# Per-slot store semaphores for the DRAM spread ring, and the last tower layer run uniformly inside the hardware loop

A Trainium2 kernel in raw Bass, reviewed for correctness before it was run.

## The reference

~~~python
import numpy as np
import jax
import jax.numpy as jnp
def _softmax(x, axis=-1):
    return jax.nn.softmax(x, axis=axis)
def _gelu(x):
    return jax.nn.gelu(x, approximate=True)
def _silu(x):
    return jax.nn.silu(x)
def _sigmoid(x):
    return jax.nn.sigmoid(x)
def _layernorm(x, axis=-1, eps=1e-05):
    m = jnp.mean(x, axis=axis, keepdims=True)
    v = jnp.var(x, axis=axis, keepdims=True)
    return (x - m) / jnp.sqrt(v + eps)
def _scatter_add(tgt, idx, src, axis=0):
    return tgt.at[idx].add(src)
def _segment_sum(src, seg, n):
    return jax.ops.segment_sum(src, seg, n)
kernel_name = 'mk_dlrm_tower_d1_rec_r8_d70751'
def setup_inputs(seed: int=0):
    np.random.seed(seed)
    _w = jnp.asarray
    def _rec_inputs():
        import jax
        import jax.numpy as jnp
        _tk = jax.random.key(seed)
        dense_ctx = jax.random.normal(jax.random.fold_in(_tk, 190), (1024, 16), jnp.float32)
        ids = jnp.stack([jax.random.randint(jax.random.fold_in(_tk, 200 + f), (1024,), 0, v, jnp.int32) for f, v in enumerate([1250, 12500, 125000, 1000, 125000, 1250, 125000, 1250, 125000, 1000, 125000, 1250, 125000, 125000, 1250, 1250, 125000, 1000, 125000, 1000, 12500, 1000, 1000, 125000, 1250, 125000, 125000, 12500, 1250, 1000, 1250, 125000, 125000, 1250, 1250, 1000, 12500, 12500, 1250])], axis=1)
        tbl_0 = 0.05 * jax.random.normal(jax.random.fold_in(_tk, 500 + 0), (1250, 16), jnp.float32)
        tbl_1 = 0.05 * jax.random.normal(jax.random.fold_in(_tk, 500 + 1), (12500, 16), jnp.float32)
        tbl_2 = 0.05 * jax.random.normal(jax.random.fold_in(_tk, 500 + 2), (125000, 16), jnp.float32)
        tbl_3 = 0.05 * jax.random.normal(jax.random.fold_in(_tk, 500 + 3), (1000, 16), jnp.float32)
        tbl_4 = 0.05 * jax.random.normal(jax.random.fold_in(_tk, 500 + 4), (125000, 16), jnp.float32)
        tbl_5 = 0.05 * jax.random.normal(jax.random.fold_in(_tk, 500 + 5), (1250, 16), jnp.float32)
        tbl_6 = 0.05 * jax.random.normal(jax.random.fold_in(_tk, 500 + 6), (125000, 16), jnp.float32)
        tbl_7 = 0.05 * jax.random.normal(jax.random.fold_in(_tk, 500 + 7), (1250, 16), jnp.float32)
        tbl_8 = 0.05 * jax.random.normal(jax.random.fold_in(_tk, 500 + 8), (125000, 16), jnp.float32)
        tbl_9 = 0.05 * jax.random.normal(jax.random.fold_in(_tk, 500 + 9), (1000, 16), jnp.float32)
        tbl_10 = 0.05 * jax.random.normal(jax.random.fold_in(_tk, 500 + 10), (125000, 16), jnp.float32)
        tbl_11 = 0.05 * jax.random.normal(jax.random.fold_in(_tk, 500 + 11), (1250, 16), jnp.float32)
        tbl_12 = 0.05 * jax.random.normal(jax.random.fold_in(_tk, 500 + 12), (125000, 16), jnp.float32)
        tbl_13 = 0.05 * jax.random.normal(jax.random.fold_in(_tk, 500 + 13), (125000, 16), jnp.float32)
        tbl_14 = 0.05 * jax.random.normal(jax.random.fold_in(_tk, 500 + 14), (1250, 16), jnp.float32)
        tbl_15 = 0.05 * jax.random.normal(jax.random.fold_in(_tk, 500 + 15), (1250, 16), jnp.float32)
        tbl_16 = 0.05 * jax.random.normal(jax.random.fold_in(_tk, 500 + 16), (125000, 16), jnp.float32)
        tbl_17 = 0.05 * jax.random.normal(jax.random.fold_in(_tk, 500 + 17), (1000, 16), jnp.float32)
        tbl_18 = 0.05 * jax.random.normal(jax.random.fold_in(_tk, 500 + 18), (125000, 16), jnp.float32)
        tbl_19 = 0.05 * jax.random.normal(jax.random.fold_in(_tk, 500 + 19), (1000, 16), jnp.float32)
        tbl_20 = 0.05 * jax.random.normal(jax.random.fold_in(_tk, 500 + 20), (12500, 16), jnp.float32)
        tbl_21 = 0.05 * jax.random.normal(jax.random.fold_in(_tk, 500 + 21), (1000, 16), jnp.float32)
        tbl_22 = 0.05 * jax.random.normal(jax.random.fold_in(_tk, 500 + 22), (1000, 16), jnp.float32)
        tbl_23 = 0.05 * jax.random.normal(jax.random.fold_in(_tk, 500 + 23), (125000, 16), jnp.float32)
        tbl_24 = 0.05 * jax.random.normal(jax.random.fold_in(_tk, 500 + 24), (1250, 16), jnp.float32)
        tbl_25 = 0.05 * jax.random.normal(jax.random.fold_in(_tk, 500 + 25), (125000, 16), jnp.float32)
        tbl_26 = 0.05 * jax.random.normal(jax.random.fold_in(_tk, 500 + 26), (125000, 16), jnp.float32)
        tbl_27 = 0.05 * jax.random.normal(jax.random.fold_in(_tk, 500 + 27), (12500, 16), jnp.float32)
        tbl_28 = 0.05 * jax.random.normal(jax.random.fold_in(_tk, 500 + 28), (1250, 16), jnp.float32)
        tbl_29 = 0.05 * jax.random.normal(jax.random.fold_in(_tk, 500 + 29), (1000, 16), jnp.float32)
        tbl_30 = 0.05 * jax.random.normal(jax.random.fold_in(_tk, 500 + 30), (1250, 16), jnp.float32)
        tbl_31 = 0.05 * jax.random.normal(jax.random.fold_in(_tk, 500 + 31), (125000, 16), jnp.float32)
        tbl_32 = 0.05 * jax.random.normal(jax.random.fold_in(_tk, 500 + 32), (125000, 16), jnp.float32)
        tbl_33 = 0.05 * jax.random.normal(jax.random.fold_in(_tk, 500 + 33), (1250, 16), jnp.float32)
        tbl_34 = 0.05 * jax.random.normal(jax.random.fold_in(_tk, 500 + 34), (1250, 16), jnp.float32)
        tbl_35 = 0.05 * jax.random.normal(jax.random.fold_in(_tk, 500 + 35), (1000, 16), jnp.float32)
        tbl_36 = 0.05 * jax.random.normal(jax.random.fold_in(_tk, 500 + 36), (12500, 16), jnp.float32)
        tbl_37 = 0.05 * jax.random.normal(jax.random.fold_in(_tk, 500 + 37), (12500, 16), jnp.float32)
        tbl_38 = 0.05 * jax.random.normal(jax.random.fold_in(_tk, 500 + 38), (1250, 16), jnp.float32)
        _rk = jax.random.fold_in(_tk, 7)
        W_top1 = 0.0693375 * jax.random.normal(jax.random.fold_in(_tk, 801), (208, 512), jnp.float32)
        W_top2 = 0.0441942 * jax.random.normal(jax.random.fold_in(_tk, 802), (512, 256), jnp.float32)
        W_top3 = 0.0625 * jax.random.normal(jax.random.fold_in(_tk, 803), (256, 1), jnp.float32)
        b_top1 = jnp.zeros((512,), jnp.float32)
        b_top2 = jnp.zeros((256,), jnp.float32)
        return (dense_ctx, ids, tbl_0, tbl_1, tbl_2, tbl_3, tbl_4, tbl_5, tbl_6, tbl_7, tbl_8, tbl_9, tbl_10, tbl_11, tbl_12, tbl_13, tbl_14, tbl_15, tbl_16, tbl_17, tbl_18, tbl_19, tbl_20, tbl_21, tbl_22, tbl_23, tbl_24, tbl_25, tbl_26, tbl_27, tbl_28, tbl_29, tbl_30, tbl_31, tbl_32, tbl_33, tbl_34, tbl_35, tbl_36, tbl_37, tbl_38, W_top1, b_top1, W_top2, b_top2, W_top3)
    dense_ctx, ids, tbl_0, tbl_1, tbl_2, tbl_3, tbl_4, tbl_5, tbl_6, tbl_7, tbl_8, tbl_9, tbl_10, tbl_11, tbl_12, tbl_13, tbl_14, tbl_15, tbl_16, tbl_17, tbl_18, tbl_19, tbl_20, tbl_21, tbl_22, tbl_23, tbl_24, tbl_25, tbl_26, tbl_27, tbl_28, tbl_29, tbl_30, tbl_31, tbl_32, tbl_33, tbl_34, tbl_35, tbl_36, tbl_37, tbl_38, W_top1, b_top1, W_top2, b_top2, W_top3 = _rec_inputs()
    def _L0_rec_setup():
        import jax, jax.numpy as jnp
        import numpy as np
        key = jax.random.key(seed)
        k1, k2, k3 = jax.random.split(key, 3)
        B, F0, D = (1024, 39, 16)
        L = 128
        hash_x = jax.random.normal(k1, (B, F0, D), dtype=jnp.float32)
        W0 = jax.random.normal(k2, (F0 * F0, L), dtype=jnp.float32) * 0.05
        W1 = jax.random.normal(k3, (F0 * (L // 2), L), dtype=jnp.float32) * 0.05
        return {'hash_x': hash_x, 'W0': W0, 'W1': W1}
    _L0_rec_all = _L0_rec_setup()
    _L0_rec_in = {k: v for k, v in _L0_rec_all.items() if k in ('W0', 'W1')}
    del _L0_rec_all
    return {'dense_ctx': dense_ctx, 'ids': ids, 'tbl_0': tbl_0, 'tbl_1': tbl_1, 'tbl_2': tbl_2, 'tbl_3': tbl_3, 'tbl_4': tbl_4, 'tbl_5': tbl_5, 'tbl_6': tbl_6, 'tbl_7': tbl_7, 'tbl_8': tbl_8, 'tbl_9': tbl_9, 'tbl_10': tbl_10, 'tbl_11': tbl_11, 'tbl_12': tbl_12, 'tbl_13': tbl_13, 'tbl_14': tbl_14, 'tbl_15': tbl_15, 'tbl_16': tbl_16, 'tbl_17': tbl_17, 'tbl_18': tbl_18, 'tbl_19': tbl_19, 'tbl_20': tbl_20, 'tbl_21': tbl_21, 'tbl_22': tbl_22, 'tbl_23': tbl_23, 'tbl_24': tbl_24, 'tbl_25': tbl_25, 'tbl_26': tbl_26, 'tbl_27': tbl_27, 'tbl_28': tbl_28, 'tbl_29': tbl_29, 'tbl_30': tbl_30, 'tbl_31': tbl_31, 'tbl_32': tbl_32, 'tbl_33': tbl_33, 'tbl_34': tbl_34, 'tbl_35': tbl_35, 'tbl_36': tbl_36, 'tbl_37': tbl_37, 'tbl_38': tbl_38, 'W_top1': W_top1, 'b_top1': b_top1, 'W_top2': W_top2, 'b_top2': b_top2, 'W_top3': W_top3, 'L0_rec_W0': _L0_rec_in['W0'], 'L0_rec_W1': _L0_rec_in['W1']}
def reference(dense_ctx, ids, tbl_0, tbl_1, tbl_2, tbl_3, tbl_4, tbl_5, tbl_6, tbl_7, tbl_8, tbl_9, tbl_10, tbl_11, tbl_12, tbl_13, tbl_14, tbl_15, tbl_16, tbl_17, tbl_18, tbl_19, tbl_20, tbl_21, tbl_22, tbl_23, tbl_24, tbl_25, tbl_26, tbl_27, tbl_28, tbl_29, tbl_30, tbl_31, tbl_32, tbl_33, tbl_34, tbl_35, tbl_36, tbl_37, tbl_38, W_top1, b_top1, W_top2, b_top2, W_top3, L0_rec_W0, L0_rec_W1):
    import jax
    import jax.numpy as jnp
    def _L0_rec_ref(hash_x, W0, W1):
        import jax, jax.numpy as jnp
        import numpy as np
        x0 = hash_x
        B, F0, D = x0.shape
        L = W0.shape[1]
        z0 = jnp.einsum('bid,bjd->bdij', x0, x0).reshape(B, D, F0 * F0)
        cur0 = jax.nn.relu(jnp.einsum('bdk,kl->bld', z0, W0))
        next_h, direct0 = jnp.split(cur0, 2, axis=1)
        Fk = next_h.shape[1]
        z1 = jnp.einsum('bid,bjd->bdij', x0, next_h).reshape(B, D, F0 * Fk)
        cur1 = jax.nn.relu(jnp.einsum('bdk,kl->bld', z1, W1))
        result = jnp.concatenate([direct0, cur1], axis=1)
        return jnp.sum(result, axis=-1)
    e = jnp.stack([tbl_0[ids[:, 0]], tbl_1[ids[:, 1]], tbl_2[ids[:, 2]], tbl_3[ids[:, 3]], tbl_4[ids[:, 4]], tbl_5[ids[:, 5]], tbl_6[ids[:, 6]], tbl_7[ids[:, 7]], tbl_8[ids[:, 8]], tbl_9[ids[:, 9]], tbl_10[ids[:, 10]], tbl_11[ids[:, 11]], tbl_12[ids[:, 12]], tbl_13[ids[:, 13]], tbl_14[ids[:, 14]], tbl_15[ids[:, 15]], tbl_16[ids[:, 16]], tbl_17[ids[:, 17]], tbl_18[ids[:, 18]], tbl_19[ids[:, 19]], tbl_20[ids[:, 20]], tbl_21[ids[:, 21]], tbl_22[ids[:, 22]], tbl_23[ids[:, 23]], tbl_24[ids[:, 24]], tbl_25[ids[:, 25]], tbl_26[ids[:, 26]], tbl_27[ids[:, 27]], tbl_28[ids[:, 28]], tbl_29[ids[:, 29]], tbl_30[ids[:, 30]], tbl_31[ids[:, 31]], tbl_32[ids[:, 32]], tbl_33[ids[:, 33]], tbl_34[ids[:, 34]], tbl_35[ids[:, 35]], tbl_36[ids[:, 36]], tbl_37[ids[:, 37]], tbl_38[ids[:, 38]]], axis=1)
    z = _L0_rec_ref(e, L0_rec_W0, L0_rec_W1)
    z = z.reshape(z.shape[0], -1)
    h = jnp.concatenate([z, dense_ctx], axis=1)
    h = jnp.maximum(h @ W_top1 + b_top1, 0.0)
    h = jnp.maximum(h @ W_top2 + b_top2, 0.0)
    y = h @ W_top3
    return y
_drawn_inputs = setup_inputs
def setup_inputs(seed=0):
    import zlib
    import numpy as np
    out = dict(_drawn_inputs(seed))
    spreads = {'b_top1': (0.0, 0.8), 'b_top2': (0.0, 0.449)}
    factors = {'tbl_0': 8.0,
     'tbl_1': 8.0,
     'tbl_2': 8.0,
     'tbl_3': 8.0,
     'tbl_4': 8.0,
     'tbl_5': 8.0,
     'tbl_6': 8.0,
     'tbl_7': 8.0,
     'tbl_8': 8.0,
     'tbl_9': 8.0,
     'tbl_10': 8.0,
     'tbl_11': 8.0,
     'tbl_12': 8.0,
     'tbl_13': 8.0,
     'tbl_14': 8.0,
     'tbl_15': 8.0,
     'tbl_16': 8.0,
     'tbl_17': 8.0,
     'tbl_18': 8.0,
     'tbl_19': 8.0,
     'tbl_20': 8.0,
     'tbl_21': 8.0,
     'tbl_22': 8.0,
     'tbl_23': 8.0,
     'tbl_24': 8.0,
     'tbl_25': 8.0,
     'tbl_26': 8.0,
     'tbl_27': 8.0,
     'tbl_28': 8.0,
     'tbl_29': 8.0,
     'tbl_30': 8.0,
     'tbl_31': 8.0,
     'tbl_32': 8.0,
     'tbl_33': 8.0,
     'tbl_34': 8.0,
     'tbl_35': 8.0,
     'tbl_36': 8.0,
     'tbl_37': 8.0,
     'tbl_38': 8.0,
     'L0_rec_W1': 8.0}
    for name, (base, spread) in spreads.items():
        noise = np.random.default_rng([zlib.crc32(name.encode()), seed]).standard_normal(out[name].shape)
        drawn = base * np.exp(spread * noise) if base else spread * noise
        out[name] = jnp.asarray(drawn.astype(out[name].dtype))
    for name, factor in factors.items():
        out[name] = (out[name] * factor).astype(out[name].dtype)
    return out
~~~

## The kernel before

This version failed with a semaphore race:

~~~text
SemaphoreRace: SP (I-75) waits for semaphore $111 x_stored >= 32, which can be met by SP (I-69) (incremented it to 16), SP (I-70) (incremented it to 32) and also by SP (I-72) (incremented it to 48), SP (I-73) (incremented it to 64): on hardware the wait may pass after either.
~~~

~~~python
from contextlib import ExitStack
import numpy as np
import concourse.bass as bass
from concourse import mybir
ALU = mybir.AluOpType
ACT = mybir.ActivationFunctionType
AX = mybir.AxisListType
F32 = mybir.dt.float32
F32R = mybir.dt.float32r
BF16 = mybir.dt.bfloat16
I32 = mybir.dt.int32
P = 128
BATCH, FIELDS, DIM, MAPS = 1024, 39, 16, 128
NEXT = MAPS // 2
DENSE, TOP1, TOP2 = 16, 512, 256
BLOCKS = BATCH // P
QUARTERS = 4
TILES = BLOCKS * QUARTERS
DT = DIM // QUARTERS
BANK = 512
COLS = DT * P
PAIR = 2
WIDE = PAIR * COLS
SHIFTS = FIELDS // 2 + 1
REP = 3
ROWS0 = REP * FIELDS
CH0 = -(-SHIFTS // REP)
CH1 = -(-FIELDS // 2)
PARTS = 3
SELS = CH0 + CH1
STEPS0 = -(-CH0 // PAIR)
STEPS1 = CH1 // PAIR
BLOCK_EVENTS = ("1D0110110110DT1", "1D01101M10110DT1", "1D01N10110110DT1", "1D0110110110DT1")
AHEAD = {"1": 0, "P": 0, "D": 0, "0": 2, "T": 3}
LAYER1 = "1PD"
TOWER = "MNY"
RING = 4
LOOK = 3
PE_LOW_LAG = 1
HEAD_EVENTS = [("T", 0), ("T", 1)] + [("0", 0)] * STEPS0 + [("0", 1)] * STEPS0 + [("T", 2)] + [("-", None)] * 4
TAIL_EVENTS = [("-", None)] * 6 + [(k, BLOCKS - 1) for k in TOWER]
SLOTS = 3
NBUF = 7
NSQ = 4
NKEPT = 4
STORE_LAG = 2
LEAD = 4
LOW_LAG = 1
RELU_LAG = 3
SUM_LAG = RELU_LAG + 2
GATHER_FIRST, FIRST_TABLES = 21, 30
GATHER_REST = 13
SPLIT_AT = 16
def plan():
    events, done = [], {}
    def add(kind, at):
        if kind in AHEAD and at >= TILES:
            return
        if kind in TOWER and at < 0:
            kind = "-"
        layer = "1" if kind in LAYER1 else kind
        n = done.get((layer, at), 0)
        done[layer, at] = n + 1
        events.append((kind, at, PAIR * n))
    for kind, tile in HEAD_EVENTS:
        add(kind, tile)
    for t in range(TILES):
        for kind in BLOCK_EVENTS[t % QUARTERS]:
            add(kind, t // QUARTERS - 1 if kind in TOWER else t + AHEAD[kind])
    for kind, b in TAIL_EVENTS:
        add(kind, b)
    return events
def spread_steps():
    found = set()
    for kinds in BLOCK_EVENTS:
        steps = [k for k in kinds if k in LAYER1]
        found |= {n for n, k in enumerate(steps) if k == "D"}
    return sorted(found)
def pairs():
    a = -np.ones((ROWS0, CH0), np.int64)
    b = -np.ones((ROWS0, CH0), np.int64)
    for s in range(SHIFTS):
        for f in range(FIELDS):
            g = (f + s) % FIELDS
            a[s % REP * FIELDS + f, s // REP] = f * FIELDS + g
            if s:
                b[s % REP * FIELDS + f, s // REP] = g * FIELDS + f
    return a, b
def selections():
    sel = np.zeros((PARTS, FIELDS, SELS, P), np.float32)
    for s in range(SHIFTS):
        for f in range(FIELDS):
            for g in (f, (f + s) % FIELDS):
                sel[:, g, s // REP, s % REP * FIELDS + f] = 1
    for f in range(FIELDS):
        sel[:, f, CH0 + f // 2, f % 2 * NEXT:f % 2 * NEXT + NEXT] = 1
    return sel.reshape(PARTS * FIELDS, SELS, P)
def own_squares():
    fold = np.zeros((ROWS0, CH0, FIELDS), np.float32)
    for s in range(SHIFTS):
        for f in range(FIELDS):
            for g in {f, (f + s) % FIELDS}:
                fold[s % REP * FIELDS + f, s // REP, g] = -1 if s else 2
    return fold
def build(nc, ids, tables, sel_in, fold_in, w0a_in, w0b_in, w1_in, dense_in, top1_in, b1_in, top2_in, b2_in,
          top3_in, eye_in, out):
    events = plan()
    n_ev = len(events)
    head = len(HEAD_EVENTS)
    per_block = sum(map(len, BLOCK_EVENTS))
    block_at = [head + per_block * b for b in range(BLOCKS)]
    KR = PARTS * FIELDS
    SPREAD = spread_steps()
    FIELDS_STEP = 2 * PAIR
    NF = FIELDS_STEP * len(SPREAD)
    counted = {"fills": "T01P" + TOWER, "slots": "T01P" + TOWER, "steps": "01PD", "copies": "T", "steps0": "0",
               "steps1": LAYER1, "kept": "PD", "low_v": "1", "low_p": "0PD"}
    upto = {}
    for name, kinds in counted.items():
        n, upto[name] = 0, []
        for kind, _, _ in events:
            n += kind in kinds
            upto[name].append(n)
    a_block = {name: to[block_at[2]] - to[block_at[1]] for name, to in upto.items()}
    assert not (a_block["slots"] % SLOTS or a_block["steps"] % NBUF or a_block["steps0"] % NSQ or a_block["kept"] % NKEPT)
    def through(name, e, i):
        return upto[name][e] + i * a_block[name]
    first, last = {}, {}
    for e, (kind, tile, c) in enumerate(events):
        layer = "1" if kind in LAYER1 else kind
        first.setdefault((layer, tile), e)
        last[layer, tile] = e
    def buf(e):
        return (upto["steps"][e] - 1) % NBUF
    def sq(e):
        return (upto["steps0"][e] - 1) % NSQ
    def kept(e):
        return (upto["kept"][e] - 1) % NKEPT
    def slot_of(e):
        return slot[(upto["slots"][e] - 1) % SLOTS]
    def user_before(e, name, back):
        n = upto[name][e] - back
        return None if n < 1 else upto[name].index(n)
    with ExitStack() as ctx:
        def sb(name, shape, dt=F32):
            return ctx.enter_context(nc.sbuf_tensor(name, shape, dt))
        def sem(name):
            return ctx.enter_context(nc.semaphore(name))
        ids_now = sb("ids_now", [P, FIELDS], I32)
        rows = sb("rows", [P, FIELDS * DIM])
        rows_kept = sb("rows_kept", [P, DIM, NF])
        xrows = sb("xrows", [NF, RING, COLS])
        rest = sb("rest", [P, DIM, FIELDS])
        parts = sb("parts", [P, DIM, PARTS, FIELDS], BF16)
        xparts = sb("xparts", [KR, RING, COLS], BF16)
        hid = sb("hid", [P, RING, COLS])
        maps = sb("maps", [P, 2, QUARTERS, COLS])
        squares = sb("squares", [P, NSQ, WIDE])
        products = sb("products", [P, NKEPT, WIDE])
        zh = sb("zh", [P, NBUF, WIDE], F32R)
        zl = sb("zl", [P, NBUF, WIDE], F32R)
        wh = sb("wh", [P, SELS, MAPS], F32R)
        wl = sb("wl", [P, SELS, MAPS], F32R)
        sel = sb("sel", [KR, SELS, P], BF16)
        fold = sb("fold", [ROWS0, CH0, FIELDS])
        eye = sb("eye", [P, P], BF16)
        eye_f = sb("eye_f", [P, P])
        feat_c = sb("feat_c", [P, P])
        feat_d = sb("feat_d", [P, P])
        act1 = sb("act1", [P, TOP1 // P, P])
        act2 = sb("act2", [P, TOP2 // P, P])
        top1 = sb("top1", [P, 2, TOP1])
        top2 = sb("top2", [P, TOP1 // P, TOP2])
        top3 = sb("top3", [P, TOP2 // P])
        b1 = sb("b1", [P, TOP1 // P])
        b2 = sb("b2", [P, TOP2 // P])
        y_row = sb("y_row", [1, BATCH])
        x_dram = nc.dram_tensor("x_dram", (RING, 2, NF // 2, COLS), F32, kind="Internal").ap()
        stage_sel = maps[:].rearrange("p a q c -> p (a q c)")[0:KR, 0:SELS * P]
        stage_w1 = squares[:].rearrange("p a c -> p (a c)")[:, 0:CH1 * MAPS]
        stage_w0a = squares[:].rearrange("p a c -> p (a c)")[0:ROWS0, CH1 * MAPS:SELS * MAPS]
        stage_w0b = products[:, 0, 0:CH0 * MAPS][0:ROWS0]
        psum = ctx.enter_context(nc.psum_tensor("psum", [P, 8, BANK], F32))
        slot = [psum[:, PAIR * s:PAIR * s + PAIR, :] for s in range(SLOTS)]
        acc = [psum[:, SLOTS * PAIR + s, :] for s in range(2)]
        ids_loaded = sem("ids_loaded")
        w_loaded = sem("w_loaded")
        sel_loaded = sem("sel_loaded")
        top_loaded = sem("top_loaded")
        gathered = sem("gathered")
        split = sem("split")
        setup_v = sem("setup_v")
        spread = [sem(f"spread{n}") for n in range(NKEPT)]
        x_stored = sem("x_stored")
        dense_loaded = sem("dense_loaded")
        folded = sem("folded")
        w_ready = sem("w_ready")
        sel_ready = sem("sel_ready")
        filled = sem("filled")
        copied = sem("copied")
        squared = sem("squared")
        multiplied = sem("multiplied")
        rounded = sem("rounded")
        low_v = sem("low_v")
        low_p = sem("low_p")
        summed = sem("summed")
        hid_ready = sem("hid_ready")
        direct_ready = sem("direct_ready")
        cur_ready = sem("cur_ready")
        direct_feats = sem("direct_feats")
        cur_feats = sem("cur_feats")
        top1_act = sem("top1_act")
        top2_act = sem("top2_act")
        y_ready = sem("y_ready")
        stored = sem("stored")
        block = ctx.enter_context(nc.Block())
        loop_from, loop_to = 1, BLOCKS - 2
        def timeline(engine, slots_of):
            for e in range(-max(LOOK, LEAD), block_at[loop_from]):
                slots_of(e, 0)
            with engine.Fori(0, loop_to - loop_from) as i:
                for e in range(block_at[loop_from], block_at[loop_from + 1]):
                    slots_of(e, i)
            for e in range(block_at[loop_to], n_ev + SUM_LAG):
                slots_of(e, 0)
        def wait_low(engine, e, i):
            if events[e][0] == "1":
                engine.wait_ge(low_v, through("low_v", e, i))
            else:
                engine.wait_ge(low_p, through("low_p", e, i))
        def spreads(e):
            return sum(events[x][0] == "D" and kept(x) == kept(e) for x in range(e + 1))
        def kind_of(e):
            return events[e][0] if 0 <= e < n_ev else None
        def place_of(e):
            return (e - head) // per_block, (e - head) % per_block
        @block.sync
        def _(sp):
            def spread_x(e, i):
                _, tile, c = events[e]
                was = user_before(e, "kept", NKEPT)
                if was is not None:
                    wait_low(sp, was, i)
                if isinstance(i, int):
                    sp.wait_ge(x_stored, 32 * (tile + 1))
                row = FIELDS_STEP * SPREAD.index(c // PAIR)
                for half in range(2):
                    src = x_dram[tile % RING, half, row // 2:row // 2 + PAIR, :]
                    sp.dma_start(products[half * NEXT:half * NEXT + NEXT, kept(e), :].rearrange("p (n c) -> p n c", n=PAIR),
                                 src.partition_broadcast(NEXT)).then_inc(spread[kept(e)], 16)
            def store_x(e, i):
                tile = events[e][1]
                sp.wait_ge(copied, through("copies", e, i))
                for half in range(2):
                    if half and not isinstance(i, int):
                        sp.wait_ge(x_stored, 32 * tile + i * (32 * QUARTERS))
                    sp.dma_start(x_dram[tile % RING, half], xrows[half * (NF // 2):(half + 1) * (NF // 2), tile % RING, :]).then_inc(x_stored, 16)
            def load_ids(b, i):
                src = ids[b] if isinstance(i, int) else ids[bass.ds(b + i, 1)].rearrange("a p f -> (a p) f")
                sp.dma_start(ids_now[:], src).then_inc(ids_loaded, 16)
            def load_dense(b, i):
                src = dense_in[b] if isinstance(i, int) else dense_in[bass.ds(b + i, 1)].rearrange("a d n -> (a d) n")
                sp.dma_start(feat_d[0:DENSE, :], src).then_inc(dense_loaded, 16)
            def slots_of(e, i):
                b, at = place_of(e)
                if kind_of(e + LEAD) == "D":
                    spread_x(e + LEAD, i)
                if kind_of(e - STORE_LAG) == "T":
                    store_x(e - STORE_LAG, i)
                if e >= head and at == GATHER_FIRST - 3 and b + 2 < BLOCKS:
                    sp.wait_ge(gathered, (b + 2) * (16 * FIELDS) + i * (16 * FIELDS))
                    load_ids(b + 2, i)
                if kind_of(e - 1) == "M" and events[e - 1][1] + 1 < BLOCKS:
                    sp.wait_ge(filled, through("fills", e - 1, i))
                    load_dense(events[e - 1][1] + 1, i)
            load_ids(0, 0)
            sp.dma_start(stage_w0a, w0a_in).then_inc(w_loaded, 16)
            sp.dma_start(stage_w0b, w0b_in).then_inc(w_loaded, 16)
            sp.dma_start(fold[:], fold_in).then_inc(w_loaded, 16)
            sp.dma_start(stage_w1, w1_in).then_inc(w_loaded, 16)
            sp.dma_start(stage_sel, sel_in).then_inc(sel_loaded, 16)
            sp.dma_start(eye_f[:], eye_in).then_inc(sel_loaded, 16)
            sp.dma_start(top1[:], top1_in).then_inc(top_loaded, 16)
            sp.dma_start(top2[:], top2_in).then_inc(top_loaded, 16)
            sp.dma_start(top3[:], top3_in).then_inc(top_loaded, 16)
            sp.dma_start(b1[:], b1_in).then_inc(top_loaded, 16)
            sp.dma_start(b2[:], b2_in).then_inc(top_loaded, 16)
            sp.wait_ge(setup_v, 1)
            load_dense(0, 0)
            sp.wait_ge(gathered, 16 * FIELDS)
            load_ids(1, 0)
            timeline(sp, slots_of)
            sp.wait_ge(y_ready, BLOCKS)
            sp.dma_start(out, y_row[:]).then_inc(stored, 16)
            sp.wait_ge(stored, 16)
        @block.gpsimd
        def _(pool):
            def gather(f):
                pool.indirect_dma_start(rows[:, f * DIM:(f + 1) * DIM], None, tables[f],
                                        bass.IndirectOffsetOnAxis(ap=ids_now[:, f:f + 1], axis=0)).then_inc(gathered, 16)
            def gather_share(tables_, n, of):
                k = len(tables_)
                for f in tables_[k * n // of:k * (n + 1) // of]:
                    gather(f)
            def slots_of(e, i):
                if e < 0:
                    return
                b, at = place_of(e)
                start = GATHER_FIRST if e >= head else per_block - head
                if at == start and b + 2 < BLOCKS:
                    pool.wait_ge(ids_loaded, 16 * (b + 3) + i * 16)
                    pool.wait_ge(split, 4 * (b + 1) + 2 + i * 4)
                s = e - LOW_LAG
                if kind_of(s) == "0":
                    pool.wait_ge(squared, through("steps0", s, i))
                    k, q, w = buf(s), sq(s), COLS * min(PAIR, CH0 - events[s][2])
                    pool.tensor_tensor(zl[0:ROWS0, k, 0:w], squares[0:ROWS0, q, 0:w],
                                       zh[0:ROWS0, k, 0:w].bitcast(F32), ALU.subtract).then_inc(low_p, 1)
                if kind_of(s) in ("P", "D"):
                    pool.wait_ge(rounded, through("steps1", s, i))
                    pool.tensor_tensor(zl[:, buf(s), :], products[:, kept(s), :], zh[:, buf(s), :].bitcast(F32),
                                       ALU.subtract).then_inc(low_p, 1)
                if at >= start and b + 2 < BLOCKS:
                    gather_share(range(FIRST_TABLES), at - start, per_block - start)
                if at < GATHER_REST and 0 <= b < BLOCKS - 1:
                    gather_share(range(FIRST_TABLES, FIELDS), at, GATHER_REST)
            pool.wait_ge(ids_loaded, 16)
            for f in range(FIELDS):
                gather(f)
            timeline(pool, slots_of)
        @block.vector
        def _(dve):
            rows_df = rows[:].rearrange("p (f d) -> p d f", d=DIM)
            def split_rows(n, b, i):
                if n == 0:
                    dve.wait_ge(gathered, 16 * FIELDS * (b + 1) + i * (16 * FIELDS))
                    if b > 0:
                        dve.wait_ge(filled, through("fills", first["T", QUARTERS * b - 1], i))
                    for k, step in enumerate(SPREAD):
                        to = rows_kept[:].rearrange("p d (h n) -> p d n h", h=2)[:, :, k * PAIR:(k + 1) * PAIR, :]
                        src = rows_df[:, :, step * FIELDS_STEP:(step + 1) * FIELDS_STEP]
                        dve.tensor_copy(to, src.rearrange("p d (n h) -> p d n h", h=2))
                    ins = dve.tensor_copy(parts[:, :, 0, :], rows_df)
                else:
                    dve.wait_ge(split, 4 * b + n + i * 4)
                if n == 1:
                    ins = dve.tensor_tensor(rest[:], rows_df, parts[:, :, 0, :], ALU.subtract)
                if n == 2:
                    ins = dve.tensor_copy(parts[:, :, 1, :], rest[:])
                if n == 3:
                    ins = dve.tensor_tensor(parts[:, :, 2, :], rest[:], parts[:, :, 1, :], ALU.subtract)
                ins.then_inc(split, 1)
            def multiply(e, i):
                kind, tile, c = events[e]
                if c == 0:
                    dve.wait_ge(hid_ready, tile + 1 + i * QUARTERS)
                to = products[:, kept(e), :].rearrange("p (a b) -> p a b", a=PAIR)
                if kind == "D":
                    src = to
                    dve.wait_ge(spread[kept(e)], 32 * spreads(e) + i * (32 * a_block["kept"] // NKEPT))
                else:
                    src = slot_of(e)
                    dve.wait_ge(filled, through("fills", e, i))
                    if kind == "1":
                        to = src
                    elif user_before(e, "kept", NKEPT) is not None:
                        wait_low(dve, user_before(e, "kept", NKEPT), i)
                dve.tensor_tensor(to, src, hid[:, tile % RING:tile % RING + 1, :].to_broadcast([P, PAIR, COLS]),
                                  ALU.mult).then_inc(multiplied, 1)
            def low(e, i):
                dve.wait_ge(rounded, through("steps1", e, i))
                dve.tensor_tensor(zl[:, buf(e), :], slot_of(e).rearrange("p a b -> p (a b)"),
                                  zh[:, buf(e), :].bitcast(F32), ALU.subtract).then_inc(low_v, 1)
            def sum_dims(which, feat, lo, b, i, ready, feats):
                dve.wait_ge(ready, QUARTERS * (b + 1) + i * QUARTERS)
                if b > 0:
                    dve.wait_ge(filled, through("fills", first["M", b - 1], i))
                dve.tensor_reduce(feat[lo:P, :], maps[lo:P, which].rearrange("p q (d b) -> p b (q d)", d=DT),
                                  AX.X, ALU.add).then_inc(feats, 1)
            def slots_of(e, i):
                b, at = place_of(e)
                if kind_of(e) in ("1", "P", "D"):
                    multiply(e, i)
                if kind_of(e - LOW_LAG) == "1":
                    low(e - LOW_LAG, i)
                if e >= head and b + 1 < BLOCKS and SPLIT_AT <= at < SPLIT_AT + 4:
                    split_rows(at - SPLIT_AT, b + 1, i)
                for c in range(BLOCKS):
                    if last["0", QUARTERS * c + QUARTERS - 1] + SUM_LAG == e:
                        sum_dims(0, feat_d, NEXT, c, i, direct_ready, direct_feats)
                    if last["1", QUARTERS * c + QUARTERS - 1] + SUM_LAG == e:
                        sum_dims(1, feat_c, 0, c, i, cur_ready, cur_feats)
            dve.memset(feat_d[0:NEXT, :], 0.0).then_inc(setup_v, 1)
            w0h = wh[0:ROWS0, 0:CH0, :].rearrange("p c m -> p (c m)")
            w0l = wl[0:ROWS0, 0:CH0, :].rearrange("p c m -> p (c m)")
            w1h = wh[:, CH0:SELS, :].rearrange("p c m -> p (c m)")
            w1l = wl[:, CH0:SELS, :].rearrange("p c m -> p (c m)")
            dve.wait_ge(w_loaded, 64)
            dve.tensor_tensor(stage_w0a, stage_w0a, stage_w0b, ALU.add).then_inc(setup_v, 1)
            dve.wait_ge(setup_v, 2)
            dve.tensor_scalar(stage_w0a, stage_w0a, 0.5, None, ALU.mult).then_inc(setup_v, 1)
            dve.wait_ge(sel_loaded, 32)
            dve.tensor_copy(sel[:].rearrange("p s m -> p (s m)"), stage_sel)
            dve.tensor_copy(eye[:], eye_f[:]).then_inc(sel_ready, 1)
            dve.wait_ge(folded, 1)
            dve.tensor_copy(stage_w0a[0:FIELDS, 0:MAPS], acc[0][0:FIELDS, 0:MAPS]).then_inc(setup_v, 1)
            dve.wait_ge(setup_v, 4)
            dve.tensor_copy(w0h, stage_w0a)
            dve.tensor_copy(w1h, stage_w1).then_inc(setup_v, 1)
            dve.wait_ge(setup_v, 5)
            dve.tensor_tensor(w0l, stage_w0a, w0h.bitcast(F32), ALU.subtract)
            dve.tensor_tensor(w1l, stage_w1, w1h.bitcast(F32), ALU.subtract).then_inc(w_ready, 1)
            for n in range(4):
                split_rows(n, 0, 0)
            timeline(dve, slots_of)
        @block.scalar
        def _(act):
            def copy_out(e, i):
                act.wait_ge(filled, through("fills", e, i))
                src = slot_of(e)[0:KR, 0, :].bitcast(BF16)[:, 0:COLS]
                act.copy(xparts[:, events[e][1] % RING, :], src)
                act.copy(xrows[:, events[e][1] % RING, :], slot_of(e)[0:NF, 1, :]).then_inc(copied, 1)
            def square(e, i):
                act.wait_ge(filled, through("fills", e, i))
                was = user_before(e, "steps0", NSQ)
                if was is not None:
                    wait_low(act, was, i)
                if upto["steps"][e] > NBUF:
                    act.wait_ge(summed, through("steps", e, i) - NBUF)
                n = min(PAIR, CH0 - events[e][2])
                src = slot_of(e)[0:ROWS0, 0:n, :].rearrange("p a b -> p (a b)")
                act.activation(squares[0:ROWS0, sq(e), 0:n * COLS], src, ACT.Square)
                act.activation(zh[0:ROWS0, buf(e), 0:n * COLS], src, ACT.Square).then_inc(squared, 1)
            def round_high(e, i):
                act.wait_ge(multiplied, through("steps1", e, i))
                if upto["steps"][e] > NBUF:
                    act.wait_ge(summed, through("steps", e, i) - NBUF)
                src = slot_of(e).rearrange("p a b -> p (a b)") if kind_of(e) == "1" else products[:, kept(e), :]
                act.copy(zh[:, buf(e), :], src).then_inc(rounded, 1)
            def relu0(tile, i):
                a = acc[(tile + 1) % 2]
                act.wait_ge(summed, through("steps", last["0", tile], i))
                act.activation(hid[0:NEXT, tile % RING, :], a[0:NEXT], ACT.Relu)
                act.activation(hid[NEXT:P, tile % RING, :], a[0:NEXT], ACT.Relu).then_inc(hid_ready, 1)
                if tile >= QUARTERS and tile % QUARTERS == 0:
                    act.wait_ge(direct_feats, tile // QUARTERS + i)
                act.activation(maps[NEXT:P, 0, tile % QUARTERS, :], a[NEXT:P], ACT.Relu).then_inc(direct_ready, 1)
            def relu1(tile, i):
                act.wait_ge(summed, through("steps", last["1", tile], i))
                if tile >= QUARTERS and tile % QUARTERS == 0:
                    act.wait_ge(cur_feats, tile // QUARTERS + i)
                act.activation(maps[:, 1, tile % QUARTERS, :], acc[tile % 2], ACT.Relu).then_inc(cur_ready, 1)
            def copy_y(e, b, i):
                to = y_row[:, b * P:(b + 1) * P] if isinstance(i, int) else y_row[:, bass.ds(b * P + i * P, P)]
                act.copy(to, slot_of(e)[0:1, 1, 0:P]).then_inc(y_ready, 1)
            def tower(e, i):
                kind, b, _ = events[e]
                act.wait_ge(filled, through("fills", e, i))
                if kind == "M":
                    for m in range(TOP1 // P):
                        ins = act.activation(act1[:, m, :], slot_of(e)[:, 0, m * P:(m + 1) * P], ACT.Relu, bias=b1[:, m:m + 1])
                    ins.then_inc(top1_act, 1)
                    if b > 0:
                        copy_y(e, b - 1, i)
                if kind == "N":
                    for m in range(TOP2 // P):
                        ins = act.activation(act2[:, m, :], slot_of(e)[:, 0, m * P:(m + 1) * P], ACT.Relu, bias=b2[:, m:m + 1])
                    ins.then_inc(top2_act, 1)
                if kind == "Y":
                    copy_y(e, b, i)
            def slots_of(e, i):
                if kind_of(e) in ("1", "P", "D"):
                    round_high(e, i)
                if kind_of(e) in ("M", "N", "Y"):
                    tower(e, i)
                if kind_of(e) == "0":
                    square(e, i)
                if kind_of(e) == "T":
                    copy_out(e, i)
                for tile in range(TILES):
                    if last["0", tile] + RELU_LAG == e:
                        relu0(tile, i)
                    if last["1", tile] + RELU_LAG == e:
                        relu1(tile, i)
            act.wait_ge(w_ready, 1)
            act.wait_ge(top_loaded, 5 * 16)
            timeline(act, slots_of)
        @block.tensor
        def _(pe):
            def third_layer(e, b, i):
                pe.wait_ge(top2_act, b + 1 + i)
                for q in range(TOP2 // P):
                    ins = pe.matmul(slot_of(e)[0:1, 1, 0:P], top3[:, q:q + 1], act2[:, q, :],
                                    start=(q == 0), stop=(q == TOP2 // P - 1))
                return ins
            def fill(e, i):
                kind, tile, c = events[e]
                was = user_before(e, "slots", SLOTS)
                if was is not None:
                    of, b = events[was][:2]
                    if of == "T":
                        pe.wait_ge(copied, through("copies", was, i))
                    elif of == "0":
                        pe.wait_ge(squared, through("steps0", was, i))
                    elif of == "P":
                        pe.wait_ge(multiplied, through("steps1", was, i))
                    elif of == "M" and b == 0:
                        pe.wait_ge(top1_act, 1)
                    elif of == "M":
                        pe.wait_ge(y_ready, b + i)
                    elif of == "N":
                        pe.wait_ge(top2_act, b + 1 + i)
                    else:
                        pe.wait_ge(low_v, through("low_v", was, i))
                to = slot_of(e)
                if kind == "Y":
                    third_layer(e, tile, i).then_inc(filled, 1)
                    return
                if kind == "M":
                    if tile > 0:
                        third_layer(e, tile - 1, i)
                    pe.wait_ge(dense_loaded, 16 * (tile + 1) + i * 16)
                    pe.wait_ge(direct_feats, tile + 1 + i)
                    pe.wait_ge(cur_feats, tile + 1 + i)
                    for m in range(TOP1 // P):
                        for q, f in enumerate((feat_c, feat_d)):
                            ins = pe.matmul(to[:, 0, m * P:(m + 1) * P], top1[:, q, m * P:(m + 1) * P], f[:],
                                            start=(q == 0), stop=(q == 1))
                    ins.then_inc(filled, 1)
                    return
                if kind == "N":
                    pe.wait_ge(top1_act, tile + 1 + i)
                    for m in range(TOP2 // P):
                        for q in range(TOP1 // P):
                            ins = pe.matmul(to[:, 0, m * P:(m + 1) * P], top2[:, q, m * P:(m + 1) * P], act1[:, q, :],
                                            start=(q == 0), stop=(q == TOP1 // P - 1))
                    ins.then_inc(filled, 1)
                    return
                if kind == "T":
                    pe.wait_ge(split, 4 * (tile // QUARTERS) + 4 + i * 4)
                    flat = to[0:KR, 0, :].bitcast(BF16)
                    for d in range(DT):
                        src = parts[:, tile % QUARTERS * DT + d, :, :].rearrange("p r f -> p (r f)")
                        pe.transpose(flat[:, d * P:(d + 1) * P], src, eye[:])
                    for d in range(DT):
                        ins = pe.transpose(to[0:NF, 1, d * P:(d + 1) * P], rows_kept[:, tile % QUARTERS * DT + d, :], eye_f[:])
                    ins.then_inc(filled, 1)
                    return
                if kind == "0" and c == 0:
                    pe.wait_ge(copied, through("copies", first["T", tile], i))
                m, s, end = (ROWS0, c, CH0) if kind == "0" else (P, CH0 + c, SELS)
                for n in range(min(PAIR, end - s)):
                    ins = pe.matmul(to[0:m, n, :], sel[:, s + n, 0:m], xparts[:, tile % RING, :], start=True, stop=True)
                ins.then_inc(filled, 1)
            def product(e, i, low):
                kind, tile, c = events[e]
                k = buf(e)
                r, w, end = (ROWS0, c, CH0) if kind == "0" else (P, CH0 + c, SELS)
                a = acc[(tile + 1) % 2] if kind == "0" else acc[tile % 2]
                chunks = range(min(PAIR, end - w))
                if low:
                    wait_low(pe, e, i)
                    for n in chunks:
                        ins = pe.matmul(a, wh[0:r, w + n, :], zl[0:r, k, n * COLS:(n + 1) * COLS],
                                        start=False, stop=(w + n == end - 1))
                    ins.then_inc(summed, 1)
                    return
                if c == 0 and kind == "0" and tile == 2:
                    pe.wait_ge(direct_ready, 1)
                if c == 0 and kind == "0" and tile >= 3:
                    pe.wait_ge(cur_ready, tile - 2 + i * QUARTERS)
                if c == 0 and kind in LAYER1:
                    pe.wait_ge(direct_ready, min(tile + 2, TILES) + i * QUARTERS)
                if kind == "0":
                    pe.wait_ge(squared, through("steps0", e, i))
                else:
                    pe.wait_ge(rounded, through("steps1", e, i))
                for n in chunks:
                    for w_ in (wh, wl):
                        pe.matmul(a, w_[0:r, w + n, :], zh[0:r, k, n * COLS:(n + 1) * COLS],
                                  start=(c == 0 and n == 0 and w_ is wh), stop=False)
            def slots_of(e, i):
                if kind_of(e) in ("0", "1", "P", "D"):
                    product(e, i, low=False)
                if kind_of(e + LOOK) in ("T", "0", "1", "P", "M", "N", "Y"):
                    fill(e + LOOK, i)
                if kind_of(e - PE_LOW_LAG) in ("0", "1", "P", "D"):
                    product(e - PE_LOW_LAG, i, low=True)
            pe.wait_ge(setup_v, 3)
            for c in range(CH0):
                ins = pe.matmul(acc[0][0:FIELDS, 0:MAPS], fold[:, c, :], stage_w0a[:, c * MAPS:(c + 1) * MAPS],
                                start=(c == 0), stop=(c == CH0 - 1))
            ins.then_inc(folded, 1)
            pe.wait_ge(sel_ready, 1)
            pe.wait_ge(w_ready, 1)
            pe.wait_ge(top_loaded, 5 * 16)
            timeline(pe, slots_of)
def kernel(**inputs):
    import concourse.bacc as bacc
    from concourse.bass_utils import run_bass_kernel_spmd
    nc = bacc.Bacc("TRN2", target_bir_lowering=False, num_devices=1)
    arrays = {}
    def given(name, a):
        a = np.ascontiguousarray(a)
        arrays[name] = a
        return nc.dram_tensor(name, a.shape, mybir.dt.from_np(a.dtype), kind="ExternalInput").ap()
    def rows_of(w, index):
        w = np.concatenate([w, np.zeros((1, w.shape[1]), w.dtype)])
        return w[index].reshape(index.shape[0], -1)
    w0 = np.asarray(inputs["L0_rec_W0"])
    w1 = np.asarray(inputs["L0_rec_W1"])
    a, b = pairs()
    w1_at = np.arange(CH1)[None, :] * P + np.arange(P)[:, None]
    w1_at[w1_at >= FIELDS * NEXT] = -1
    t1 = np.asarray(inputs["W_top1"])
    top1 = np.zeros((P, 2, TOP1), t1.dtype)
    top1[:, 0] = t1[NEXT:NEXT + MAPS]
    top1[NEXT:, 1] = t1[0:NEXT]
    top1[0:DENSE, 1] = t1[NEXT + MAPS:]
    args = [
        given("ids_dram", np.asarray(inputs["ids"]).reshape(BLOCKS, P, FIELDS)),
        [given(f"tbl_{f}_dram", np.asarray(inputs[f"tbl_{f}"])) for f in range(FIELDS)],
        given("sel_dram", selections().reshape(PARTS * FIELDS, SELS * P)),
        given("fold_dram", own_squares()),
        given("w0a_dram", rows_of(w0, a)),
        given("w0b_dram", rows_of(w0, b)),
        given("w1_dram", rows_of(w1, w1_at)),
        given("dense_dram", np.asarray(inputs["dense_ctx"]).reshape(BLOCKS, P, DENSE).transpose(0, 2, 1)),
        given("top1_dram", top1),
        given("b1_dram", np.asarray(inputs["b_top1"]).reshape(-1, P).T),
        given("top2_dram", np.asarray(inputs["W_top2"]).reshape(-1, P, TOP2).transpose(1, 0, 2)),
        given("b2_dram", np.asarray(inputs["b_top2"]).reshape(-1, P).T),
        given("top3_dram", np.asarray(inputs["W_top3"]).reshape(-1, P).T),
        given("eye_dram", np.eye(P, dtype=np.float32)),
        nc.dram_tensor("y_dram", (1, BATCH), F32, kind="ExternalOutput").ap(),
    ]
    build(nc, *args)
    r = run_bass_kernel_spmd(nc, [arrays], core_ids=[0])
    return r.results[0]["y_dram"].reshape(BATCH, 1)
~~~

## The change

The rows that layer 1 takes by DMA broadcast go through a four-slot DRAM ring. Each slot now has its own store semaphore, one DMA stores a whole tile, and SP waits for tile t+1's store during tile t's last spread. The third tower layer now runs in every M event, including the one that serves as loop template, so the first M computes a dummy block from a zeroed `act2` into a scratch strip at the front of `y_row`. Waits on `y_ready` and the final output slice are shifted to match.

~~~diff
--- before.py
+++ after.py
@@ -129,8 +129,9 @@
     for e, (kind, tile, c) in enumerate(events):
         layer = "1" if kind in LAYER1 else kind
         first.setdefault((layer, tile), e)
         last[layer, tile] = e
+    last_spread = {tile: e for e, (kind, tile, _) in enumerate(events) if kind == "D"}
     def buf(e):
         return (upto["steps"][e] - 1) % NBUF
     def sq(e):
         return (upto["steps0"][e] - 1) % NSQ
@@ -173,9 +174,9 @@
         top2 = sb("top2", [P, TOP1 // P, TOP2])
         top3 = sb("top3", [P, TOP2 // P])
         b1 = sb("b1", [P, TOP1 // P])
         b2 = sb("b2", [P, TOP2 // P])
-        y_row = sb("y_row", [1, BATCH])
+        y_row = sb("y_row", [1, P + BATCH])
         x_dram = nc.dram_tensor("x_dram", (RING, 2, NF // 2, COLS), F32, kind="Internal").ap()
         stage_sel = maps[:].rearrange("p a q c -> p (a q c)")[0:KR, 0:SELS * P]
         stage_w1 = squares[:].rearrange("p a c -> p (a c)")[:, 0:CH1 * MAPS]
         stage_w0a = squares[:].rearrange("p a c -> p (a c)")[0:ROWS0, CH1 * MAPS:SELS * MAPS]
@@ -190,9 +191,9 @@
         gathered = sem("gathered")
         split = sem("split")
         setup_v = sem("setup_v")
         spread = [sem(f"spread{n}") for n in range(NKEPT)]
-        x_stored = sem("x_stored")
+        x_stored = [sem(f"x_stored{n}") for n in range(RING)]
         dense_loaded = sem("dense_loaded")
         folded = sem("folded")
         w_ready = sem("w_ready")
         sel_ready = sem("sel_ready")
@@ -240,22 +241,21 @@
                 _, tile, c = events[e]
                 was = user_before(e, "kept", NKEPT)
                 if was is not None:
                     wait_low(sp, was, i)
-                if isinstance(i, int):
-                    sp.wait_ge(x_stored, 32 * (tile + 1))
+                if tile == 0 and c // PAIR == SPREAD[0]:
+                    sp.wait_ge(x_stored[0], 16)
                 row = FIELDS_STEP * SPREAD.index(c // PAIR)
                 for half in range(2):
+                    if half and e == last_spread[tile] and tile + 1 < TILES:
+                        sp.wait_ge(x_stored[(tile + 1) % RING], 16 * ((tile + 1) // RING + 1) + i * 16)
                     src = x_dram[tile % RING, half, row // 2:row // 2 + PAIR, :]
                     sp.dma_start(products[half * NEXT:half * NEXT + NEXT, kept(e), :].rearrange("p (n c) -> p n c", n=PAIR),
                                  src.partition_broadcast(NEXT)).then_inc(spread[kept(e)], 16)
             def store_x(e, i):
                 tile = events[e][1]
                 sp.wait_ge(copied, through("copies", e, i))
-                for half in range(2):
-                    if half and not isinstance(i, int):
-                        sp.wait_ge(x_stored, 32 * tile + i * (32 * QUARTERS))
-                    sp.dma_start(x_dram[tile % RING, half], xrows[half * (NF // 2):(half + 1) * (NF // 2), tile % RING, :]).then_inc(x_stored, 16)
+                sp.dma_start(x_dram[tile % RING].rearrange("h n c -> (h n) c"), xrows[:, tile % RING, :]).then_inc(x_stored[tile % RING], 16)
             def load_ids(b, i):
                 src = ids[b] if isinstance(i, int) else ids[bass.ds(b + i, 1)].rearrange("a p f -> (a p) f")
                 sp.dma_start(ids_now[:], src).then_inc(ids_loaded, 16)
             def load_dense(b, i):
@@ -289,10 +289,10 @@
             load_dense(0, 0)
             sp.wait_ge(gathered, 16 * FIELDS)
             load_ids(1, 0)
             timeline(sp, slots_of)
-            sp.wait_ge(y_ready, BLOCKS)
-            sp.dma_start(out, y_row[:]).then_inc(stored, 16)
+            sp.wait_ge(y_ready, BLOCKS + 1)
+            sp.dma_start(out, y_row[:, P:]).then_inc(stored, 16)
             sp.wait_ge(stored, 16)
         @block.gpsimd
         def _(pool):
             def gather(f):
@@ -389,8 +389,9 @@
                     if last["0", QUARTERS * c + QUARTERS - 1] + SUM_LAG == e:
                         sum_dims(0, feat_d, NEXT, c, i, direct_ready, direct_feats)
                     if last["1", QUARTERS * c + QUARTERS - 1] + SUM_LAG == e:
                         sum_dims(1, feat_c, 0, c, i, cur_ready, cur_feats)
+            dve.memset(act2[:], 0.0)
             dve.memset(feat_d[0:NEXT, :], 0.0).then_inc(setup_v, 1)
             w0h = wh[0:ROWS0, 0:CH0, :].rearrange("p c m -> p (c m)")
             w0l = wl[0:ROWS0, 0:CH0, :].rearrange("p c m -> p (c m)")
             w1h = wh[:, CH0:SELS, :].rearrange("p c m -> p (c m)")
@@ -450,19 +451,19 @@
                 if tile >= QUARTERS and tile % QUARTERS == 0:
                     act.wait_ge(cur_feats, tile // QUARTERS + i)
                 act.activation(maps[:, 1, tile % QUARTERS, :], acc[tile % 2], ACT.Relu).then_inc(cur_ready, 1)
             def copy_y(e, b, i):
-                to = y_row[:, b * P:(b + 1) * P] if isinstance(i, int) else y_row[:, bass.ds(b * P + i * P, P)]
+                at = (b + 1) * P + i * P
+                to = y_row[:, at:at + P] if isinstance(i, int) else y_row[:, bass.ds(at, P)]
                 act.copy(to, slot_of(e)[0:1, 1, 0:P]).then_inc(y_ready, 1)
             def tower(e, i):
                 kind, b, _ = events[e]
                 act.wait_ge(filled, through("fills", e, i))
                 if kind == "M":
                     for m in range(TOP1 // P):
                         ins = act.activation(act1[:, m, :], slot_of(e)[:, 0, m * P:(m + 1) * P], ACT.Relu, bias=b1[:, m:m + 1])
                     ins.then_inc(top1_act, 1)
-                    if b > 0:
-                        copy_y(e, b - 1, i)
+                    copy_y(e, b - 1, i)
                 if kind == "N":
                     for m in range(TOP2 // P):
                         ins = act.activation(act2[:, m, :], slot_of(e)[:, 0, m * P:(m + 1) * P], ACT.Relu, bias=b2[:, m:m + 1])
                     ins.then_inc(top2_act, 1)
@@ -487,9 +488,10 @@
             timeline(act, slots_of)
         @block.tensor
         def _(pe):
             def third_layer(e, b, i):
-                pe.wait_ge(top2_act, b + 1 + i)
+                if b >= 0 or not isinstance(i, int):
+                    pe.wait_ge(top2_act, b + 1 + i)
                 for q in range(TOP2 // P):
                     ins = pe.matmul(slot_of(e)[0:1, 1, 0:P], top3[:, q:q + 1], act2[:, q, :],
                                     start=(q == 0), stop=(q == TOP2 // P - 1))
                 return ins
@@ -503,12 +505,10 @@
                     elif of == "0":
                         pe.wait_ge(squared, through("steps0", was, i))
                     elif of == "P":
                         pe.wait_ge(multiplied, through("steps1", was, i))
-                    elif of == "M" and b == 0:
-                        pe.wait_ge(top1_act, 1)
                     elif of == "M":
-                        pe.wait_ge(y_ready, b + i)
+                        pe.wait_ge(y_ready, b + 1 + i)
                     elif of == "N":
                         pe.wait_ge(top2_act, b + 1 + i)
                     else:
                         pe.wait_ge(low_v, through("low_v", was, i))
@@ -516,10 +516,9 @@
                 if kind == "Y":
                     third_layer(e, tile, i).then_inc(filled, 1)
                     return
                 if kind == "M":
-                    if tile > 0:
-                        third_layer(e, tile - 1, i)
+                    third_layer(e, tile - 1, i)
                     pe.wait_ge(dense_loaded, 16 * (tile + 1) + i * 16)
                     pe.wait_ge(direct_feats, tile + 1 + i)
                     pe.wait_ge(cur_feats, tile + 1 + i)
                     for m in range(TOP1 // P):
~~~

## The check

The check is the build for the chip, then a run in the instruction-level simulator with its race detector on. The run must end, and the outputs must be finite and agree with the reference within bounds. The ways it can end:

A. it passes
B. a data race: two accesses to the same memory (SBUF, PSUM or DRAM) that nothing orders, a PSUM bank conflict among them
C. a semaphore race: a wait that different increments can meet, or an increment or clear that is not ordered with a wait and can change what the wait sees
D. deadlock or hang: instructions wait on each other for ever, whether the build finds the cycle, the simulator stops, or the run times out
E. NaN or inf turns up in an output or on the way
F. wrong values: finite, but they differ from the reference by more than the check allows
G. a read of memory that was never written or still holds another tile's data, or an access out of bounds
H. the build refuses the kernel: no space, an operand or instruction that the hardware rules do not allow, or a check of the builder such as low-precision accumulation
I. the chip stops the program with an error

## The review, before the run

Events: the head has 15 and a full block 62. Block 0 is static, blocks 1 to 5 are the loop with block 1 as template, and blocks 6, 7 and the tail are static. `SPREAD` is [1, 8], so `NF` is 8.

**x_stored.** `RING` equals `QUARTERS`, so each slot semaphore gets 16 per block.
- Tile 0 is awaited before its first spread. Every other tile is awaited by `sp.wait_ge(x_stored[(tile + 1) % RING], 16 * ((tile + 1) // RING + 1) + i * 16)`.
- Template tile 7 waits for 48+16i on slot 0. Real tile 8+4i is that slot's store number 3+i, so the values match. Tile 30 waits for 128 on slot 3, the eighth store.
- Store t+1 is issued at the start of tile t-1 (T two events earlier), before the wait in tile t. SP cannot block itself.
- The next store on the same semaphore is t+5, issued at the start of tile t+3. Only one store per semaphore is ever outstanding at a wait, so the old ambiguity is gone.
- Tile t+1's first spread is issued at index 12 or 13 of tile t, after that wait at index 8 or 9.

**x_dram reuse.** Store t+4 follows tile t's reads: spread semaphore, DVE multiply, `multiplied`, ACT `round_high`, later `copy_out`, `copied`, then SP.

**xrows reuse.** `copy_out` of t+4 must follow store t's read. SP's wait precedes the second half of tile t-1's last spread. DVE needs both halves (32), and ACT follows DVE through `multiplied`. Tile 0 is covered by its explicit wait.

**products and spread.** The slot is refilled after `wait_low` on the user four back, which is Pool's read after ACT's. DVE waits for all 32 of each D, and eight D per block over four slots gives 64i. Safe.

**Tower in the loop.** Template M has block 0, so iteration i runs the third layer for block i-1.
- `top2_act >= 0 + i` is 0 at i=0, and N has run i times before iteration i.
- The column is `(b + 1) * P + i * P` = 128i, so block k lands at 128(k+1). The last is 1024 to 1151 in a 1152-wide row, and `y_row[:, P:]` is exactly 1024 wide.
- `y_ready` gets eight M increments plus one Y, which is 9 = `BLOCKS + 1`. Reuse of an M slot waits for b+1+i, which is that M's own increment and follows its four activations on ACT.
- `act2` is zeroed by DVE before the increment that takes `setup_v` to 1. PE waits for `setup_v` 3 and ACT for `w_ready`, so the dummy layer reads zeros and writes finite zeros.

**Template conditions elsewhere.** `sum_dims` skips its `filled` wait for `feat_c` in the loop because the template block is 0. DVE's earlier multiplies already waited for later `filled` values, so M's read is ordered. Relu, `gathered`, `ids_loaded`, `dense_loaded` and `split` counts advance by whole blocks. Per-block counts 54, 56, 16 and 8 divide by 3, 7, 4 and 4.

**PSUM.** The accumulators alternate between banks 6 and 7. `cur_ready >= tile - 2` and `direct_ready >= tile + 2` separate PE from ACT. M uses both banks of a slot and releases them through `y_ready`.

**Layout and space.** `h n c -> (h n) c` matches `rows_kept`'s h-major order. SBUF is about 190 KB per partition, under the roughly 208 KiB the Trainium skill's SBUF page gives as usable. The row DMA has matching [8, 512] sides.

**Numerics.** The change leaves the three-product fp32r scheme alone, and the dummy column never reaches the output.

**Least trusted.** The register-addressed ACT write `y_row[:, bass.ds(at, P)]` and the register wait that starts at 0 were never emitted before, because the old template skipped the third layer. The loop as a whole also lies past the point where the earlier run stopped. Both compute valid numbers for i = 0 to 4.

Chances: A 0.74, B 0.06, C 0.05, D 0.03, E 0.01, F 0.05, G 0.02, H 0.03, I 0.01.

Forecast: A

## The result

The version passed the check.

## Why

The earlier run shows the old fault. One `x_stored` served every tile, with two DMAs per tile. The wait for 32 could be met by SP I-69 and I-70, and also by I-72 and I-73. The new version passes with one semaphore per ring slot and one DMA per tile. No run shows the rest of the change on its own.

**Store semaphores.** A full block's four quarters hold 15, 16, 16 and 15 events. From tile 3 on, T for tile t stands in quarter t-3 (the first three stand in the head), and its store is issued two events later, at the start of quarter t-2.
- The wait for tile t+1 comes during quarter t. The next store on that semaphore, for tile t+5, is issued at the start of quarter t+3. So one store at most is outstanding at a wait.
- In the template, tile 7 waits on slot 0 for 16 × (8 // 4 + 1) + 16i = 48 + 16i. Tile 8+4i is that slot's store number 3+i.
- Without the `i * 16`, later trips would pass on an old store (not run).

**Ring and row reuse.** SP waits for tile t+1's store before the second half of tile t's last spread.
- That half feeds `spread`, then the DVE multiply, `multiplied`, and ACT's `round_high`. ACT therefore reaches a later `copy_out` only after the store has read `xrows`.
- The same chain, then `copied`, puts the store of tile t+4 behind tile t's reads of `x_dram`.

**Tower.** The template M has block 0, and the loop makes five trips. The old `if tile > 0` and `if b > 0` would have left the third layer and `copy_y` out of all five.
- By count, `y_ready` would then reach at most 4 (M of blocks 5 to 7, and Y). A wait for a larger value would never be met. That version stopped earlier on the race, so this was not run.
- Now each of eight M events and the Y increments it, which gives `BLOCKS + 1`. Block k goes to column 128(k+1), and `y_row[:, P:]` drops only the dummy strip.
- The M slot is released at `y_ready` b+1+i, that M's own increment. Under the new count the old `b + i` would be met by the M before it, so PE could overwrite the bank ACT still reads (not run).
- `top2_act >= i` on trip i equals the number of N events already done.

**Dummy layer.** `dve.memset(act2[:], 0.0)` stands before the memset that increments `setup_v`, and PE waits for `setup_v` 3. Without it the first M would multiply never-written memory, which the simulator fills with NaN (not run).

**Not settled.** The pass does not show the margin of the numbers. Nor does it show whether the wait had to stand between the two halves rather than before both.

## On a chip

No chip run is shown, so real timing, speed and the rounding of the fp32r products stay open. The Trainium skill's page "DMA: Bandwidth & Descriptors" says an HWDGE transfer on fewer than 16 engines raises its semaphore early and only the full 16 means the data has landed; the waits on `x_stored` are for full multiples of 16 with at most one store outstanding per semaphore, which fits that rule. The `act2` memset carries no increment of its own, so its visibility to PE rests on the later DVE increments of `setup_v` in the code.

## The review in hindsight

The forecast was right. The deciding step was counting stores against waits per slot: store t+1 goes out at the start of tile t-1, store t+5 at the start of tile t+3, and the wait lies in tile t, so "only one store per semaphore is ever outstanding at a wait". That answers the earlier tool message directly.

The second deciding step was treating the template M as block 0 and following `top2_act`, `y_ready` and the `y_row` column over the trips, up to 9 increments and 1152 columns.

It was thinner on the unchanged loop waits. "Relu, `gathered`, `ids_loaded`, `dense_loaded` and `split` counts advance by whole blocks" is stated without numbers, although the review itself says the loop lies past the point where the earlier run stopped. It also did not count out that the old `y_ready` total would fall short, which gives a reason for changing the tower together with the store semaphores.

## What to carry to other kernels

When several DMAs in flight share one semaphore and a wait counts only some of them, give each buffer slot its own and check that the next increment on it is issued only after the wait for the last one. When a block is emitted once as a loop template, look for Python conditions on its index, such as `if b > 0`: they are decided once for every trip. If a first trip is made uniform by dummy work, recount the increments, shift the output slice, and initialise what the dummy work reads.
